# A change to a kernel

A Trainium2 kernel in Tile. Each change is traced through the code before it is run; then its result is given, and at the end why.

## The inputs

The reference program's inputs, by name, type and shape:

~~~text
L0_attn_x: float32 [2, 2048, 256]
L0_attn_ln_gamma: float32 [256]
L0_attn_ln_beta: float32 [256]
L0_attn_W_in: float32 [1024, 256]
L0_attn_conv_w: float32 [512, 1, 4]
L0_attn_conv_b: float32 [512]
L0_attn_W_out: float32 [256, 512]
L0_attn_A: float32 [16, 16]
L0_attn_Bm: float32 [16, 512]
L0_attn_Cm: float32 [16, 512]
L0_ffn_Wq: float32 [256, 512]
L0_ffn_bq: float32 [512]
L0_ffn_bn_gamma: float32 [64]
L0_ffn_bn_beta: float32 [64]
L0_ffn_sub_key0: float32 [32, 32]
L0_ffn_sub_key1: float32 [32, 32]
L0_ffn_expert_down: float32 [256, 256]
L0_ffn_expert_up: float32 [256, 256]
L1_attn_Wq: float32 [256, 256]
L1_attn_bq: float32 [256]
L1_attn_Wk: float32 [256, 256]
L1_attn_bk: float32 [256]
L1_attn_Wv: float32 [256, 256]
L1_attn_bv: float32 [256]
L1_attn_Wo: float32 [256, 256]
L1_attn_bo: float32 [256]
L1_ffn_gate_w: float32 [8, 256]
L1_ffn_gate_b: float32 [8]
L1_ffn_w1: float32 [8, 256, 1024]
L1_ffn_b1: float32 [8, 1024]
L1_ffn_w2: float32 [8, 1024, 256]
L1_ffn_b2: float32 [8, 256]
~~~

## The kernel

This version passes the check below. Parts that the changes do not touch are left out, as marked.

~~~python
from contextlib import ExitStack
import numpy as np
import concourse.bass as bass
import concourse.tile as tile
from concourse import mybir
from concourse._compat import with_exitstack
F32 = mybir.dt.float32
I32 = mybir.dt.int32
AF = mybir.ActivationFunctionType
ALU = mybir.AluOpType
AX = mybir.AxisListType
PSUM = bass.MemoryType.PSUM
DRAM = bass.MemoryType.DRAM
P = 128
B, L, D = 2, 2048, 256
T = B * L
NT = T // P
SW = 512
NST = T // SW
TPS = SW // P
SPB = L // SW
EPS = 1e-5
DI, DS, DC = 512, 16, 4
NI = DI // P
TAU = 4
NBLK = SW // TAU
PERIOD, SLOT = 68.0, 17.0
PLAN = dict(
    n2=-10, n2T=-5.5, v=-0.5, e=3, x0=2.5, c0=7, x1=10, c1=14, x2=17, c2=21,
    x3=22, c3=37, r0=9, r1=12.5, r2=16.5, r3=20, s=25, n1=8, n1T=13, z0=23,
    z1=32, z2=42, z3=48, y0=32, y1=38, y2=44, y3=50, rs=46, o0=59, o1=63.5,
    q0=31, q1=34, q2=41, q3=41, g0=51, g1=61, root0=50, root1=68, root2=85, root3=102,
# ... lines 33 to 35 left out
ZW = 2064
RW = D + 2
NOROW = 1.0 * 2 ** 20
NPC = 2
PH, PQ, PK = 8, 64, 32
PE_N = 256
SENT = -5.0
GONE = -1e30
AH, HD = 16, 16
NG = 2
MASKED = -1e30
LEAD = 20
E, FF, CAP = 8, 1024, 640
NF = FF // P
NC = CAP // P
PP_GAMMA, PP_BETA, PP_CW, PP_CB, PP_BQ, PP_BNG, PP_BNB, PP_RB, PP_QROW, PP_B1 = 0, 2, 4, 20, 24, 28, 29, 30, 34, 38
PP_N = PP_B1 + E * NF
M_ID, M_TRI, M_ONE, M_MASK, M_AVG, M_SEL = range(6)
# ... lines 54 to 85 left out
):
    nc = tc.nc
    V, S, G, PE = nc.vector, nc.scalar, nc.gpsimd, nc.tensor
    keep = ctx.enter_context(tc.tile_pool(name="keep", bufs=1))
    dram = ctx.enter_context(tc.tile_pool(name="dram", bufs=1, space=DRAM))
    x_t = x.rearrange("b (t p) d -> p (b t) d", p=P)
    out_t = out.rearrange("b (t p) d -> p (b t) d", p=P)
    xr = keep.tile([P, NT, D], F32, name="xr")
    mats = keep.tile([P, 6, P], F32, name="mats")
    pp = keep.tile([P, PP_N], F32, name="pp")
    small = keep.tile([P, 20 + NT], F32, name="small")
    nhalf = keep.tile([P, 64], F32, name="nhalf")
    nc.sync.dma_start(mats, c_mats)
    for st in range(NST):
# ... lines 100 to 104 left out
    ident = mats[:, M_ID, :]
    def col(c, n=1):
        return pp[:, c:c + n]
    buf = dram.tile([E * CAP, RW], F32, name="buf")
    res = dram.tile([T, D], F32, name="res")
    res_t = res.rearrange("(t p) d -> p t d", p=P)
    def transposed(psum_pool, src, dc, tag="tp"):
        ps = psum_pool.tile([P, SW], F32, tag=tag, name="ps_tp")
        for k in range(TPS):
            PE.transpose(ps[:, k * P:(k + 1) * P], src[:, k, dc * P:(dc + 1) * P], ident)
        return ps
    with tc.tile_pool(name="xt", bufs=1) as xt:
        xnT1 = xt.tile([P, 2, T], F32, name="xnT1")
        with ExitStack() as c1:
            wp = c1.enter_context(tc.tile_pool(name="l0_w", bufs=1))
            w_in_sb = wp.tile([P, 2, 2 * DI], F32, name="w_in_sb")
            w_out_sb = wp.tile([P, NI, D], F32, name="w_out_sb")
            wq_sb = wp.tile([P, 2, PH * PQ], F32, name="wq_sb")
            down_sb = wp.tile([P, 2, PE_N], F32, name="down_sb")
            up_sb = wp.tile([P, 2, D], F32, name="up_sb")
            gate_sb = wp.tile([P, 2, E], F32, name="gate_sb")
            gb = wp.tile([P, E], F32, name="gb")
            bo_b = wp.tile([P, D], F32, name="bo_b")
            cpad = wp.tile([P, TAU, DI], F32, name="cpad")
            bw = wp.tile([P, 2, 32], F32, name="bw")
            lt = wp.tile([P, P], F32, name="lt")
            tt = wp.tile([DS, TAU, 32], F32, name="tt")
            pw = wp.tile([DS, 12, DS], F32, name="pw")
            dg = wp.tile([P, NPC, DC, P], F32, name="dg")
            kb = wp.tile([P, P], F32, name="kb")
            bn_a = wp.tile([P, 1], F32, name="bn_a")
            bn_b = wp.tile([P, NI], F32, name="bn_b")
            cnt = wp.tile([P, E], F32, name="cnt")
            s1 = wp.tile([P, NT], F32, name="s1")
            b1 = wp.tile([P, NT], F32, name="b1")
            s1p = wp.tile([P, NT], F32, name="s1p")
            s2 = wp.tile([P, NT], F32, name="s2")
            b2n = wp.tile([P, NT], F32, name="b2n")
            halo, carry = [], []
            for b in range(B):
                halo.append(wp.tile([P, NI, DC - 1], F32, name=f"halo{b}"))
                carry.append(wp.tile([DS, 1], F32, name=f"carry{b}"))
            with ExitStack() as c0:
                wk = c0.enter_context(tc.tile_pool(name="s_k", bufs=1))
                ps1 = c0.enter_context(tc.tile_pool(name="s_p1", bufs=1, space=PSUM))
                ps2 = c0.enter_context(tc.tile_pool(name="s_p2", bufs=2, space=PSUM))
                an = wk.tile([DS, 10, DS], F32, name="an")
                at = wk.tile([DS, 10, DS], F32, name="at")
                wx_sb = wk.tile([P, NI, D], F32, name="wx_sb")
                bt_sb = wk.tile([P, NI, DS], F32, name="bt_sb")
# ... lines 155 to 160 left out
                G.memset(cpad, 0.0)
                for i in range(TAU):
                    g = 32 * (TAU - 1 - i)
                    nc.scalar.dma_start(cpad[g:g + DS, i, :], cm)
# ... lines 165 to 173 left out
                G.memset(cnt, 0.0)
# ... lines 175 to 181 left out
                for i in range(2):
                    xg.append(wk.tile([P, TPS, D + 1], F32, name=f"xg{i}"))
                    G.memset(xg[i][:, :, D:], 1.0)
                psg = ps1.tile([P, D + 1], F32, name="ps_g0")
                psh = ps1.tile([P, P + 1], F32, name="ps_g1")
                mv = wk.tile([P, NT, 2], F32, name="mv")
                def gather_rows(st):
                    ts = slice(st * TPS, (st + 1) * TPS)
                    m, v = mv[:, ts, 0], mv[:, ts, 1]
                    stats = wk.tile([P, TPS, 6], F32, name="ln_stats", bufs=2)
# ... lines 192 to 204 left out
                    r2 = wk.tile([P, TPS], F32, name="r2", bufs=2)
# ... lines 206 to 217 left out
                def small_mm(lhsT, rhs, dst):
                    ps = ps2.tile([P, SW], F32, tag="h", name="ps_h")
                    n = rhs.free_size()
                    PE.matmul(ps[:DS, :n], lhsT, rhs, start=True, stop=True)
                    V.tensor_copy(dst, ps[:DS, :n])
                def flat(a):
                    return a.rearrange("p a b -> p (a b)")
                def powers():
                    t4 = wk.tile([DS, TAU, 32], F32, name="t4")
                    id32 = wk.tile([DS, 32], F32, name="id32")
# ... lines 228 to 245 left out
                    ps = ps1.tile([P, SW], F32, tag="mm", name="ps_mm")
# ... lines 247 to 255 left out
                    ps = ps1.tile([P, SW], F32, tag="mm", name="ps_mm")
# ... lines 257 to 274 left out
                kn = wk.tile([P, P], F32, name="kn")
                kt = wk.tile([P, P], F32, name="kt")
                k2 = wk.tile([P, 1], F32, name="k2")
# ... lines 278 to 285 left out
                ps = ps1.tile([P, SW], F32, tag="mm", name="ps_mm")
                PE.transpose(ps[:, :P], kn, ident)
                V.tensor_copy(kb, ps[:, :P])
                gm = wk.tile([P, 2, D + 1], F32, name="gm")
                V.tensor_scalar(gm[:, 0, :], psg, 1.0 / T, None, ALU.mult)
                V.tensor_scalar(gm[:, 1, P:], psh, 1.0 / T, None, ALU.mult)
                ps = ps1.tile([P, SW], F32, tag="mm", name="ps_mm")
                PE.transpose(ps[:, :P], gm[:, 0, P:D], ident)
                V.tensor_copy(gm[:, 1, 0:P], ps[:, :P])
                wgw = wk.tile([P, 2, PH * PQ], F32, name="wgw")
                for o in range(2):
                    ps = ps2.tile([P, SW], F32, tag="h", name="ps_gw")
# ... lines 298 to 302 left out
                psm = ps1.tile([P, 2 * NI], F32, tag="st", name="ps_st")
# ... lines 304 to 314 left out
                mq = wk.tile([P, 2 * NI], F32, name="mq")
                acc1 = wk.tile([P, 4], F32, name="acc1")
                dev = wk.tile([P, NI], F32, name="dev")
# ... lines 318 to 323 left out
                ps = ps1.tile([P, 2 * NI], F32, tag="st", name="ps_st")
                PE.matmul(ps[:, 0:1], mats[:, M_AVG, :], acc1[:, 0:1], start=True, stop=True)
                mean = wk.tile([P, 1], F32, name="mean")
# ... lines 327 to 331 left out
                ps = ps1.tile([P, 2 * NI], F32, tag="st", name="ps_st")
# ... lines 333 to 340 left out
            wk = c1.enter_context(tc.tile_pool(name="l0_k", bufs=1))
            ps1 = c1.enter_context(tc.tile_pool(name="l0_p1", bufs=1, space=PSUM))
            ps2 = c1.enter_context(tc.tile_pool(name="l0_p2", bufs=2, space=PSUM))
            NG16 = PH * 2
            sc2 = []
            for i in range(2):
                sc2.append(wk.tile([P, NG16, PK + 4], F32, name=f"sc{i}"))
                G.memset(sc2[i], SENT)
            ones4 = mats[:, M_SEL, 0:4]
            plan = []
            def at(t, f, *args):
                plan.append((t, len(plan), f, args))
            def mamba(st, t0):
                b = st // SPB
                rows = xr[:, st * TPS:(st + 1) * TPS, :]
                h = {}
                def affine(dst, src, k, bias, scale):
                    t = st * TPS + k
                    S.activation(dst[:, k, :], src[:, k, :], AF.Identity, bias=bias[:, t:t + 1], scale=scale[:, t:t + 1])
                def rows_twice(k):
                    if k == 0:
                        h["xn2"] = wk.tile([P, TPS, D], F32, tag="xn", name="xn2")
                        h["xn2T"] = wk.tile([P, 2, SW], F32, name="xn2T")
                    affine(h["xn2"], rows, k, b2n, s2)
                def rows_twice_turned(dc):
                    h["tp"] = transposed(ps1, h["xn2"], dc)
                def rows_twice_taken(dc):
                    S.activation(
                        h["xn2T"][:, dc, :], h["tp"], AF.Identity, bias=col(PP_BETA + dc), scale=col(PP_GAMMA + dc)
                    )
                def rows_once(k):
                    if k == 0:
                        h["xn"] = wk.tile([P, TPS, D], F32, tag="xn", name="xn")
                        xnTs[st] = wk.tile([P, 2, SW], F32, name="xnT")
                    affine(h["xn"], rows, k, b1, s1)
                def rows_once_turned(dc):
                    h["tp"] = transposed(ps1, h["xn"], dc)
                def rows_once_taken(dc):
                    S.copy(xnTs[st][:, dc, :], h["tp"])
                def inputs():
                    pv = h["pv"] = ps1.tile([P, SW], F32, tag="sm", name="ps_v")
                    for dc in range(2):
                        for i in range(TAU):
                            g = 32 * (TAU - 1 - i)
                            PE.matmul(
                                pv[g:g + 32, 0:NBLK], bw[:, dc, :], h["xn2T"][:, dc, i::TAU],
                                start=(dc == 0), stop=(dc == 1),
                            )
                def inputs_taken():
                    h["v"] = wk.tile([P, NBLK], F32, name="v_sb")
                    V.tensor_copy(h["v"], h["pv"][:, 0:NBLK])
                    h["xc"] = wk.tile([P, NI, SW], F32, name="xc")
                def proj(m):
                    ps = ps2.tile([P, SW], F32, tag="mm", name="ps_mm")
                    for dc in range(2):
                        PE.matmul(
                            ps, w_in_sb[:, dc, m * P:(m + 1) * P], h["xn2T"][:, dc], start=(dc == 0), stop=(dc == 1)
                        )
                    return ps
                def x_part(m):
                    xp = h["xp", m] = wk.tile([P, DC - 1 + SW], F32, name="xp", bufs=2)
                    h["xps", m] = proj(m)
                    S.copy(xp[:, 0:DC - 1], halo[b][:, m, :])
                def x_taken(m):
                    xp = h["xp", m]
                    S.copy(xp[:, DC - 1:], h["xps", m])
                    S.copy(halo[b][:, m, :], xp[:, SW:])
                def conv_pe(m):
                    ps = h["cp", m] = ps1.tile([P, SW], F32, tag="y", name="ps_c")
                    xp = h["xp", m]
                    for k in range(DC):
                        PE.matmul(ps, dg[:, m, k, :], xp[:, k:k + SW], start=(k == 0), stop=(k == DC - 1))
                def conv_pe_gate(m):
                    S.activation(h["xc"][:, m, :], h["cp", m], AF.Sigmoid, bias=col(PP_CB + m))
                def conv_pe_end(m):
                    xc = h["xc"][:, m, :]
                    V.scalar_tensor_tensor(xc, h["cp", m], col(PP_CB + m), xc, ALU.add, ALU.mult)
                def conv_dve(m, k):
                    w = PP_CW + DC * m
                    xp = h["xp", m]
                    if k == 0:
                        acc = h["acc", m] = wk.tile([P, SW], F32, name="acc", bufs=2)
                        V.tensor_scalar(acc, xp[:, DC - 1:], col(w + DC - 1), col(PP_CB + m), ALU.mult, ALU.add)
                    else:
                        acc = h["acc", m]
                        V.scalar_tensor_tensor(acc, xp[:, k - 1:k - 1 + SW], col(w + k - 1), acc, ALU.mult, ALU.add)
                def conv_dve_gate(m):
                    S.activation(h["xc"][:, m, :], h["acc", m], AF.Sigmoid)
                def conv_dve_end(m):
                    G.tensor_tensor(h["xc"][:, m, :], h["acc", m], h["xc"][:, m, :], ALU.mult)
                def ends():
                    h["sm"] = ps1.tile([P, SW], F32, tag="sm", name="ps_e")
                    PE.matmul(h["sm"][:DS, 0:NBLK], lt[:, 0:DS], h["v"], start=True, stop=True)
                def ends_taken():
                    hx = h["hx"] = wk.tile([DS, NBLK + 1], F32, name="hx")
                    V.tensor_copy(hx[:, 0:1], carry[b])
                    V.tensor_copy(hx[:, 1:], h["sm"][:DS, 0:NBLK])
                def scan_round(r):
                    d, n, hx = 4 ** r, NBLK + 1, h["hx"]
                    ps = h["sm"] = ps1.tile([P, SW], F32, tag="sm", name="ps_h")
                    js = [j for j in (1, 2, 3) if j * d < n]
                    for j in js:
                        PE.matmul(
                            ps[:DS, j * d:n], pw[:, 3 * r + j - 1, :], hx[:, 0:n - j * d],
                            start=(j == 1), stop=(j == js[-1]),
                        )
                def scan_added(r):
                    d, n, hx = 4 ** r, NBLK + 1, h["hx"]
                    V.tensor_tensor(hx[:, d:], hx[:, d:], h["sm"][:DS, d:n], ALU.add)
                    if r == 3:
                        V.tensor_copy(carry[b], hx[:, NBLK:])
                def states():
                    hx = h["hx"]
                    ps = h["sm"] = ps1.tile([P, SW], F32, tag="sm", name="ps_s")
                    PE.matmul(ps[:, 0:NBLK], lt, h["v"], start=True, stop=False)
                    PE.matmul(
                        ps[:, 0:NBLK], tt.rearrange("p a b -> p (a b)"), hx[:, 0:NBLK], start=False, stop=True
                    )
                def states_taken():
                    h["s"] = wk.tile([P, NBLK], F32, name="s_sb")
                    V.tensor_copy(h["s"], h["sm"][:, 0:NBLK])
                def z_part(m):
                    h["zps", m] = proj(NI + m)
                def z_gate(m):
                    h["sz", m] = wk.tile([P, SW], F32, name="sz", bufs=2)
                    S.activation(h["sz", m], h["zps", m], AF.Sigmoid)
                def y_part(m):
                    ps = h["y", m] = ps1.tile([P, TAU, NBLK], F32, tag="y", name="ps_y")
                    for i in range(TAU):
                        PE.matmul(ps[:, i, :], cpad[:, i, m * P:(m + 1) * P], h["s"], start=True, stop=True)
                def y_end(m):
                    xc = h["xc"][:, m, :]
                    y3 = xc.rearrange("p (k i) -> p k i", i=TAU)
                    V.tensor_tensor(y3, h["y", m].rearrange("p i k -> p k i"), y3, ALU.add)
                def y_gate(m):
                    xc = h["xc"][:, m, :]
                    G.tensor_tensor(xc, xc, h["sz", m], ALU.mult)
                def rows_sum(k):
                    affine(rows, rows, k, b1, s1p)
                def out(n):
                    ps = h["o", n] = ps2.tile([P, 2, D], F32, tag="mm", name="ps_o")
                    for k in range(2):
                        c0 = (2 * n + k) * P
                        for m in range(NI):
                            PE.matmul(
                                ps[:, k, :], h["xc"][:, m, c0:c0 + P], w_out_sb[:, m, :],
                                start=(m == 0), stop=(m == NI - 1),
                            )
                def out_end(n):
                    V.tensor_tensor(rows[:, 2 * n:2 * n + 2, :], rows[:, 2 * n:2 * n + 2, :], h["o", n], ALU.add)
                def go(name, f, *args, add=0.0):
                    at(t0 + PLAN[name] + add, f, *args)
# ... lines 493 to 503 left out
                for m in range(NI):
                    go(f"x{m}", x_part, m)
                    go(f"x{m}", x_taken, m, add=2)
                    if m < NPC:
                        go(f"c{m}", conv_pe, m)
                        go(f"c{m}", conv_pe_gate, m, add=4)
                        go(f"c{m}", conv_pe_end, m, add=5.2)
                    else:
# ... lines 512 to 514 left out
                        go(f"c{m}", conv_dve_end, m, add=6.2)
# ... lines 516 to 532 left out
            def experts(st, t0):
# ... lines 534 to 536 left out
                def queries(m):
                    if m == 0:
                        h["qn"] = wk.tile([P, NI, SW], F32, name="qn", bufs=2)
                    ps = h["qps", m] = ps2.tile([P, SW], F32, tag="q", name="ps_q")
                    for dc in range(2):
                        PE.matmul(
                            ps, wq_sb[:, dc, m * P:(m + 1) * P], xnTs[st][:, dc, :], start=(dc == 0), stop=(dc == 1)
                        )
                def queries_taken(m):
                    ps = h["qps", m]
                    h["sq", m] = wk.tile([P, SW], F32, name="sq", bufs=2)
                    S.activation(h["sq", m], ps, AF.Square, bias=bn_b[:, m:m + 1], scale=bn_a)
                    S.activation(h["qn"][:, m, :], ps, AF.Identity, bias=bn_b[:, m:m + 1], scale=bn_a)
                def norms(m):
                    if m == 0:
                        h["psn"] = ps1.tile([P, TPS, NG16], F32, tag="ms", name="ps_ms")
                    sq = h.pop(("sq", m))
                    for k in range(TPS):
                        PE.matmul(
                            h["psn"][:, k, 4 * m:4 * m + 4], sq[:, k * P:(k + 1) * P], ones4, start=True, stop=True
                        )
                def norms_end():
                    h["rn"] = wk.tile([P, TPS, NG16], F32, name="rn")
                    V.tensor_scalar(h["rn"], h["psn"], 1e-24, None, ALU.max)
                def norms_root(k):
                    G.tensor_tensor(h["rn"][:, k, :], h["rn"][:, k, :], nhalf[:, :NG16], ALU.pow)
                def gelus(ec):
                    if ec == 0:
                        h["gl"] = wk.tile([P, 2, SW], F32, name="gl", bufs=2)
                    ps = h["gps", ec] = ps2.tile([P, SW], F32, tag="q", name="ps_q")
                    for dc in range(2):
                        PE.matmul(
                            ps, down_sb[:, dc, ec * P:(ec + 1) * P], xnTs[st][:, dc, :], start=(dc == 0), stop=(dc == 1)
                        )
                def gelus_taken(ec):
                    S.activation(h["gl"][:, ec, :], h["gps", ec], AF.Gelu)
                def cosines(k):
                    ps = h["sc", k] = ps2.tile([P, SW], F32, tag="q", name="ps_q")
                    for m in range(NI):
                        PE.matmul(
                            ps[:, m * P:(m + 1) * P], h["qn"][:, m, k * P:(k + 1) * P], kb, start=True, stop=True
                        )
                def cosines_end(k):
                    V.tensor_tensor(
                        sc2[k % 2][:, :, 0:PK],
                        h["sc", k].rearrange("p (g k) -> p g k", k=PK),
                        h["rn"][:, k, :].unsqueeze(2).to_broadcast([P, NG16, PK]),
                        ALU.mult,
                    )
                def largest(k, n):
                    if n == 0:
                        h["m8"] = wk.tile([P, NG16, 8], F32, name="m8", bufs=2)
                    for g in range(4 * n, 4 * n + 4):
                        V.max(h["m8"][:, g, :], sc2[k % 2][:, g, 0:PK])
                    if n == 3:
                        V.memset(h["m8"][:, :, 4:8], SENT)
                def exponentials(k):
                    h["ex"] = wk.tile([P, NG16, PK], F32, name="ex", bufs=2)
                    h["e8"] = wk.tile([P, NG16, 4], F32, name="e8", bufs=2)
                    h["mr"] = wk.tile([P, NG16, PK + 4], F32, name="mr", bufs=2)
                    S.activation(h["ex"], sc2[k % 2][:, :, 0:PK], AF.Exp)
                    S.activation(h["e8"], h["m8"][:, :, 0:4], AF.Exp)
                def replaced(k, n):
                    for g in range(4 * n, 4 * n + 4):
                        V.match_replace(
                            out=h["mr"][:, g, :], in_to_replace=h["m8"][:, g, :], in_values=sc2[k % 2][:, g, :],
                            imm_value=GONE,
                        )
                def weights(k):
                    ex = h["ex"]
                    V.scalar_tensor_tensor(ex, h["mr"][:, :, 0:PK], GONE / 10, ex, ALU.is_lt, ALU.mult)
                    sums = wk.tile([P, NG16], F32, name="sums", bufs=2)
                    V.tensor_reduce(sums, h["e8"], AX.X, ALU.add)
                    V.reciprocal(sums, sums)
                    h["e4"] = e4 = ex.rearrange("p (g z) k -> p g z k", z=2)
                    r2 = sums.rearrange("p (g z) -> p g z", z=2)
                    t1 = wk.tile([P, PH], F32, name="t1", bufs=2)
                    h["tail"] = wk.tile([P, 1], F32, name="tail", bufs=2)
                    V.tensor_reduce(t1, e4[:, :, 0, 8:], AX.X, ALU.add)
                    V.tensor_tensor(t1, t1, r2[:, :, 0], ALU.mult)
                    V.tensor_reduce(h["tail"], t1, AX.X, ALU.add)
                    h["e0"] = wk.tile([P, PH, 8], F32, name="e0", bufs=2)
                    V.tensor_tensor(r2[:, :, 0], r2[:, :, 0], r2[:, :, 1], ALU.mult)
                    V.tensor_tensor(
                        h["e0"], e4[:, :, 0, 0:8], r2[:, :, 0].unsqueeze(2).to_broadcast([P, PH, 8]), ALU.mult
                    )
                def products(k, n):
                    hs = slice(n * PH // 2, (n + 1) * PH // 2)
                    prod = wk.tile([P, PH // 2, 8, PK], F32, name="prod", bufs=4)
                    V.tensor_tensor(
                        prod,
                        h["e0"][:, hs, :].unsqueeze(3).to_broadcast([P, PH // 2, 8, PK]),
                        h["e4"][:, hs, 1, :].unsqueeze(2).to_broadcast([P, PH // 2, 8, PK]),
                        ALU.mult,
                    )
                    h["pf", k, n] = prod.rearrange("p h a b -> p h (a b)")
                def folded(k):
                    pf = h["pf", k, 0]
                    G.tensor_tensor(pf, pf, h["pf", k, 1], ALU.add)
                    G.tensor_tensor(pf[:, 0:2], pf[:, 0:2], pf[:, 2:4], ALU.add)
                    G.tensor_tensor(pf[:, 0, PE_N - 1:], pf[:, 0, PE_N - 1:], h["tail"], ALU.add)
                def pairs_turned(k):
                    ps = h["pt", k] = ps2.tile([P, 2, P], F32, tag="q", name="ps_q")
                    for ec in range(2):
                        for n in range(2):
                            PE.matmul(
                                ps[:, ec, :], h["pf", k, 0][:, n, ec * P:(ec + 1) * P], ident,
                                start=(n == 0), stop=(n == 1),
                            )
                def pairs_end(k):
                    here = slice(k * P, (k + 1) * P)
                    if k % 2 == 0:
                        h["cT"] = wk.tile([P, 2, 2 * P], F32, name="cT", bufs=2)
                    V.tensor_tensor(h["cT"][:, :, (k % 2) * P:(k % 2 + 1) * P], h["pt", k], h["gl"][:, :, here], ALU.mult)
                def up(n):
                    ps = h["up", n] = ps2.tile([P, 2, D], F32, tag="q", name="ps_o")
                    for k in range(2):
                        for ec in range(2):
                            PE.matmul(
                                ps[:, k, :], h["cT"][:, ec, k * P:(k + 1) * P], up_sb[:, ec, :], start=(ec == 0), stop=(ec == 1)
                            )
                def up_end(n):
                    V.tensor_tensor(rows[:, 2 * n:2 * n + 2, :], rows[:, 2 * n:2 * n + 2, :], h["up", n], ALU.add)
                    if n == 0:
                        h["stats"] = wk.tile([P, TPS, 6], F32, name="ln_stats")
                        h["lm"] = wk.tile([P, TPS, 2], F32, name="ln_mv")
                    for k in range(2 * n, 2 * n + 2):
                        V.bn_stats(h["stats"][:, k, :], rows[:, k, :])
                        V.bn_aggr(h["lm"][:, k, :], h["stats"][:, k, :])
                def scales():
                    ls = h["ls"] = wk.tile([P, 2, TPS], F32, name="ln_s")
                    lm = h["lm"]
                    G.tensor_scalar(ls[:, 0, :], lm[:, :, 1], EPS, None, ALU.add)
                    G.tensor_tensor(ls[:, 0, :], ls[:, 0, :], nhalf[:, :TPS], ALU.pow)
                    G.tensor_tensor(ls[:, 1, :], lm[:, :, 0], ls[:, 0, :], ALU.mult)
                    G.tensor_scalar(ls[:, 1, :], ls[:, 1, :], -1.0, None, ALU.mult)
                def normalised(k):
                    if k == 0:
                        h["xn1"] = wk.tile([P, TPS, RW], F32, name="xn1")
                    ls = h["ls"]
                    S.activation(
                        h["xn1"][:, k, 0:D], rows[:, k, :], AF.Identity, bias=ls[:, 1, k:k + 1], scale=ls[:, 0, k:k + 1]
                    )
                def with_bias():
                    G.tensor_tensor(rows, rows, bo_b.unsqueeze(1).to_broadcast([P, TPS, D]), ALU.add)
                def normalised_turned(dc):
                    h["tp"] = transposed(ps1, h["xn1"], dc)
                def normalised_taken(dc):
                    S.copy(xnT1[:, dc, tok], h["tp"])
                def gates():
                    h["pg"] = ps1.tile([P, TPS, E], F32, tag="ms", name="ps_ms")
                    for k in range(TPS):
                        c0 = st * SW + k * P
                        for dc in range(2):
                            PE.matmul(
                                h["pg"][:, k, :], xnT1[:, dc, c0:c0 + P], gate_sb[:, dc, :],
                                start=(dc == 0), stop=(dc == 1),
                            )
                def over_e(a):
                    return a.unsqueeze(2).to_broadcast([P, TPS, E])
                def over_t(a):
                    return a.unsqueeze(1).to_broadcast([P, TPS, E])
                def chosen():
                    lg = wk.tile([P, TPS, E], F32, name="lg")
                    r1 = wk.tile([P, TPS], F32, name="r1")
                    oh = h["oh"] = wk.tile([P, TPS, E], F32, name="oh")
                    el = h["el"] = wk.tile([P, TPS, E], F32, name="el")
                    V.tensor_tensor(lg, h["pg"], over_t(gb), ALU.add)
                    V.tensor_reduce(r1, lg, AX.X, ALU.max)
                    V.tensor_tensor(el, lg, over_e(r1), ALU.subtract)
                    V.tensor_tensor(oh, lg, over_e(r1), ALU.is_equal)
                    V.tensor_tensor(oh, oh, over_t(small[:, 0:E]), ALU.mult)
                    V.tensor_reduce(r1, oh, AX.X, ALU.max)
                    V.tensor_tensor(oh, oh, over_e(r1), ALU.is_equal)
                def chosen_exp():
                    S.activation(h["el"], h["el"], AF.Exp)
                def counted():
                    pc = h["pc"] = ps1.tile([P, 2, TPS, E], F32, tag="ms", name="ps_ms")
                    oh_f = h["oh"].rearrange("p k e -> p (k e)")
                    for n, m in enumerate((M_TRI, M_ONE)):
                        PE.matmul(pc[:, n].rearrange("p k e -> p (k e)"), mats[:, m, :], oh_f, start=True, stop=True)
                def placed(n):
                    pc, oh = h["pc"], h["oh"]
                    if n == 0:
                        tp = h["tp"] = wk.tile([P, TPS], F32, name="tp")
                        V.tensor_reduce(tp, h["el"], AX.X, ALU.add)
                        V.reciprocal(tp, tp)
                        base = h["base"] = wk.tile([P, TPS, E], F32, name="base")
                        for k in range(TPS):
                            V.tensor_copy(base[:, k, :], cnt)
                            V.tensor_tensor(cnt, cnt, pc[:, 1, k, :], ALU.add)
                        V.tensor_tensor(base, base, pc[:, 0], ALU.add)
                        return
                    base, tp = h["base"], h["tp"]
                    kp = wk.tile([P, TPS, E], F32, name="kp")
                    V.tensor_scalar(kp, base, float(CAP), None, ALU.is_lt)
# ... lines 733 to 735 left out
                    kept = wk.tile([P, TPS], F32, name="kept")
                    slot = wk.tile([P, TPS], F32, name="slot")
# ... lines 738 to 743 left out
                    slot_s = h["slot_s"] = wk.tile([P, TPS], I32, name="slot_s", bufs=2)
                    V.tensor_copy(slot_s, slot)
                def sent(k):
                    G.indirect_dma_start(
                        buf, bass.IndirectOffsetOnAxis(ap=h["slot_s"][:, k:k + 1], axis=0), h["xn1"][:, k, :], None,
                        bounds_check=E * CAP - 1, oob_is_err=False,
                    )
                def go(name, f, *args, add=0.0):
                    at(t0 + PLAN[name] + add, f, *args)
                for m in range(NI):
                    go(f"q{m}", queries, m)
                    go(f"q{m}", queries_taken, m, add=2)
                    go(f"q{m}", norms, m, add=4.2)
                go("q3", norms_end, add=6)
# ... lines 758 to 760 left out
                for k in range(TPS):
                    t = SLOT * k
                    go(f"root{k}", norms_root, k)
# ... lines 764 to 769 left out
                    go("tile", weights, k, add=t + 8.5)
# ... lines 771 to 797 left out
            ET = mybir.EngineType
# ... lines 799 to 801 left out
        with ExitStack() as c3:
            wp = c3.enter_context(tc.tile_pool(name="a_w", bufs=1))
            wk = c3.enter_context(tc.tile_pool(name="a_k", bufs=1))
            ps_m = c3.enter_context(tc.tile_pool(name="a_m", bufs=7, space=PSUM))
            ps1 = c3.enter_context(tc.tile_pool(name="a_1", bufs=1, space=PSUM))
            wr_sb = wp.tile([P, 2, 4, P], F32, name="wr_sb")
            wv_sb = wp.tile([P, 2, D], F32, name="wv_sb")
            wo_sb = wp.tile([P, NG, D], F32, name="wo_sb")
            bv_b = wp.tile([P, D], F32, name="bv_b")
# ... lines 811 to 816 left out
            NKT = L // P
            VW = 8 * (HD + 1) + 15
            units = [(b, g, z) for b in range(B) for g in range(NG) for z in range(2)]
            NU = len(units)
            scores_of = [(qb, kt) for qb in range(SPB) for kt in range(TPS * (qb + 1))]
            SPU = len(scores_of)
# ... lines 823 to 833 left out
            def bank(shape):
                return ps_m.tile(shape, F32, tag="p1", name="ps_p1")
            qk_d = dram.tile([B, 2, 2, P, L], F32, name="qk_d")
            held = [[wp.tile([P, L], F32, name=f"{rows}{n}") for rows in ("qT", "kT")] for n in range(3)]
            def prepared(n):
                G.memset(held[n][0], 0.0)
                G.memset(held[n][1], 1.0)
            def cleared(u):
                G.memset(held[u % 3][0], 0.0)
            prepared(0)
            mpads = [wp.tile([P, P], F32, name=f"mpad{i}") for i in range(2)]
            for m in mpads:
                G.memset(m, 0.0)
            mask_w = wp.tile([P, SW], F32, name="mask_w")
            G.memset(mask_w, 0.0)
            G.tensor_copy(mask_w[:, SW - P:], mats[:, M_MASK, :])
            vas = [wp.tile([P, NKT, VW], F32, name=f"va{i}") for i in range(2)]
            G.memset(vas[0], 1.0)
            va = {(b, g): vas[(b * NG + g) % 2] for b in range(B) for g in range(NG)}
            def project(b, c, i, o):
                here = slice(c * SW, (c + 1) * SW)
                tok = slice(b * L + c * SW, b * L + (c + 1) * SW)
                if (i, o) == (0, 0):
                    rope["tab"] = wk.tile([P, 3, SW], F32, name="tab")
# ... lines 858 to 864 left out
                if o == 0:
                    rope["rot"] = wk.tile([P, 2, SW], F32, name="rot", bufs=2)
                    V.scalar_tensor_tensor(rope["rot"], both, bias, tab[:, 0:2, :], ALU.add, ALU.mult)
                else:
                    rot = rope["rot"]
                    t2 = wk.tile([P, 2, SW], F32, name="t2")
# ... lines 871 to 873 left out
            def fetch(u, c0, c1):
                b, g, z = units[u]
                here = slice(c0 * SW, c1 * SW)
                for i, d in enumerate((qT, kT)):
                    d[u] = held[u % 3][i]
                    for j in range(4):
                        r = (4 * g + j) * HD
                        nc.sync.dma_start(d[u][32 * j:32 * j + HD, here], qk_d[b, i, z, r:r + HD, here])
# ... lines 882 to 898 left out
            def largest(n, j):
                u, (qt, kc) = n // SPU, largest_of[n % SPU]
                nk = qt // TPS + 1
                if (u, qt) not in mx:
                    mx[u, qt] = wk.tile([P, 4, SPB], F32, name="mx", bufs=12)
# ... lines 904 to 922 left out
            def into_queries(u, qb):
                ps = bank([P, SW])
                PE.transpose(ps[:, 0:P], mpads[(u * SPB + qb) % 2], ident)
                for k in range(TPS):
                    c0 = qb * SW + k * P
                    to = qT[u][:, c0:c0 + P]
                    V.scalar_tensor_tensor(to, ps[:, 0:P], col(PP_QROW + k), to, ALU.mult, ALU.add)
            def scores(n, j):
# ... lines 931 to 938 left out
                p = pt[n, j] = wk.tile([P, SW], F32, name="pt", bufs=8)
# ... lines 940 to 945 left out
            def weighted(n, half):
# ... lines 947 to 950 left out
                if kt == half == 0:
                    av[u, qb] = ps1.tile([P, SW], F32, tag="av", name="ps_av")
# ... lines 953 to 961 left out
            def taken(u, qb):
                av_sb[u, qb] = wk.tile([P, SW], F32, name="av_sb", bufs=2)
                S.copy(av_sb[u, qb], av.pop((u, qb)))
            def divided(u, qb):
                b, g, z = units[u]
                if z == 0 and qb == 0:
                    ctx_sb[b, g] = wk.tile([P, NKT, 2, 4 * HD], F32, name="ctx_sb")
# ... lines 969 to 972 left out
                rd = wk.tile([P, TPS, 4], F32, name="rd", bufs=2)
# ... lines 974 to 980 left out
            def turned(u, qb):
                b, g, z = units[u]
                ps = bank([P, SW])
                for k in range(TPS):
                    PE.transpose(
                        ps[:, k * P:(k + 1) * P],
                        ctx_sb[b, g][:, qb * TPS + k].rearrange("p z d -> p (z d)"), ident,
                    )
                cT[u, qb] = wk.tile([P, SW], F32, name="cT")
                S.copy(cT[u, qb], ps)
# ... lines 991 to 1005 left out
            def after(step, f, *args):
                more.setdefault(step, []).append((f, args))
# ... lines 1008 to 1040 left out
            ET = mybir.EngineType
# ... lines 1042 to 1054 left out
    with ExitStack() as c4:
        wa = c4.enter_context(tc.tile_pool(name="e_a", bufs=2, reuse_waits="tile"))
        wp = c4.enter_context(tc.tile_pool(name="e_w", bufs=2, reuse_waits="tile"))
        wk = c4.enter_context(tc.tile_pool(name="e_k", bufs=2, reuse_waits="tile"))
        ps2 = c4.enter_context(tc.tile_pool(name="e_p", bufs=2, space=PSUM, reuse_waits="tile"))
        HC = CAP // 2
        out_r = out.rearrange("b l d -> (b l) d")
        ld = {}
        def loaded(e):
            xe = wa.tile([P, NC, RW], F32, name="xe")
            nc.sync.dma_start(xe, buf[e * CAP:(e + 1) * CAP, :].rearrange("(c p) d -> p c d", p=P))
            w1_sb = wa.tile([P, 2, FF], F32, name="w1_sb")
            nc.sync.dma_start(w1_sb, w1[e].rearrange("(c p) f -> p c f", p=P))
            w2_sb = wp.tile([P, NF, D], F32, name="w2_sb")
            nc.sync.dma_start(w2_sb, w2[e].rearrange("(c p) d -> p c d", p=P))
            row = wk.tile([P, NC], I32, name="row")
            V.tensor_scalar(row, xe[:, :, D + 1], NOROW, None, ALU.add)
            rs = wk.tile([P, NC, D], F32, name="rs")
# ... lines 1073 to 1078 left out
        b2_b = wp.tile([P, E, D], F32, name="b2_b", bufs=1)
        loaded(0)
        nc.scalar.dma_start(b2_b.rearrange("p e d -> p (e d)"), b2.rearrange("e d -> (e d)").partition_broadcast(P))
        for e in range(E):
            xe, w1_sb, w2_sb, row, rs = ld.pop(e)
            xeT = wk.tile([P, 2, CAP], F32, name="xeT")
            for dc in range(2):
                for c0, n in ((0, 4), (4, 1)):
                    ps = ps2.tile([P, SW], F32, tag="tp", name="ps_tp")
# ... lines 1088 to 1090 left out
            hT = wk.tile([P, NF, CAP], F32, name="hT")
            for f in range(NF):
                ps = ps2.tile([P, 2, SW], F32, tag="h", name="ps_h")
# ... lines 1094 to 1105 left out
            for c in range(NC):
                ps = ps2.tile([P, D], F32, tag="eo", name="ps_eo")
# ... lines 1108 to 1111 left out
                eo = wk.tile([P, D], F32, name="eo", bufs=6)
# ... lines 1113 to 1122 left out
    mats = np.zeros((P, 6, P), f)
# ... lines 1124 to 1139 left out
def _by_unit(a):
    a = a.reshape(a.shape[:-1] + (2, NG, 4 * HD))
    return np.swapaxes(a, -3, -2).reshape(a.shape[:-3] + (D,))
def _layout(i):
    f = np.float32
    mats, small, tab = _constants()
# ... lines 1146 to 1151 left out
    pp[:, PP_BNG] = np.tile(i["L0_ffn_bn_gamma"], 2)
    pp[:, PP_BNB] = np.tile(i["L0_ffn_bn_beta"], 2)
# ... lines 1154 to 1169 left out
        cm=i["L0_attn_Cm"],
# ... lines 1171 to 1191 left out
def kernel(**inputs):
# ... lines 1193 to 1196 left out
    for name, a in _layout({k: np.asarray(v) for k, v in inputs.items()}).items():
        a = np.ascontiguousarray(a)
        arrays[f"in_{name}"] = a
        args[name] = nc.dram_tensor(f"in_{name}", a.shape, mybir.dt.from_np(a.dtype), kind="ExternalInput").ap()
    args["out"] = nc.dram_tensor("out_x", (B, L, D), F32, kind="ExternalOutput").ap()
# ... lines 1202 to 1206 left out
~~~

## The check

Each version is built for the chip and then run in the instruction-level simulator with its race detector on. The run must end, and the outputs must be finite and agree with the reference within bounds. A version can fail by a data race, a semaphore race, a deadlock, NaN or inf, wrong values, a read of memory that it has not written, or a refusal by the build. The simulator fills memory that was never written with NaN and refuses most reads of bytes that still belong to an earlier tile. Tile gives a tile its slot at its first write; tiles of one tag take their slots in the order in which the code first writes them, while other ready work may be reordered; a deadlock over slots is found when the kernel is built. The race detector takes semaphore waits and drains, with what follows from them, as order. Queue order serves between TensorE's matmuls and transposes, except in the row-tile case below; on another engine it does not order a compute instruction's write after an earlier compute instruction's read, whatever the distance. It also counts as data races, when nothing orders them, two engines on one PSUM bank and 32-partition quadrant, reads included; two matmuls from different row tiles of one tiling mode into one bank and quadrant; and two Pool instructions in which different Q7 cores both read or both write the same 16 partitions, the cores being counted from each operand's start partition. A wait on an engine's compute instruction covers its earlier compute instructions. Most reads of SBUF or PSUM bytes last written under another tensor's name are refused, padding included.

## Change 1, to the kernel above

~~~diff
--- before.py
+++ after.py
@@ -27,9 +27,9 @@
 PERIOD, SLOT = 68.0, 17.0
 PLAN = dict(
     n2=-10, n2T=-5.5, v=-0.5, e=3, x0=2.5, c0=7, x1=10, c1=14, x2=17, c2=21,
-    x3=22, c3=37, r0=9, r1=12.5, r2=16.5, r3=20, s=25, n1=8, n1T=13, z0=23,
-    z1=32, z2=42, z3=48, y0=32, y1=38, y2=44, y3=50, rs=46, o0=59, o1=63.5,
-    q0=31, q1=34, q2=41, q3=41, g0=51, g1=61, root0=50, root1=68, root2=85, root3=102,
+    x3=22, c3=28, r0=9, r1=12.5, r2=16.5, r3=20, s=25, n1=8, n1T=13, z0=23,
+    z1=32, z2=42, z3=48, y0=35.5, y1=40, y2=45, y3=50, rs=46, o0=59, o1=63.5,
+    q0=31, q1=34, q2=41, q3=41, g0=51, g1=61, norm=44,
     tile=57, turn=81, up=101.5, ls=145, xn1=151.5, bo=158, xn1T=156.5, gate=162, choose=171, count=185,
     place=193, sent0=198, sent1=205, sent2=206, sent3=212,
 )
@@ -125,7 +125,7 @@
             gate_sb = wp.tile([P, 2, E], F32, name="gate_sb")
             gb = wp.tile([P, E], F32, name="gb")
             bo_b = wp.tile([P, D], F32, name="bo_b")
-            cpad = wp.tile([P, TAU, DI], F32, name="cpad")
+            crep = wp.tile([P, DI], F32, name="crep")
             bw = wp.tile([P, 2, 32], F32, name="bw")
             lt = wp.tile([P, P], F32, name="lt")
             tt = wp.tile([DS, TAU, 32], F32, name="tt")
@@ -134,7 +134,7 @@
             kb = wp.tile([P, P], F32, name="kb")
             bn_a = wp.tile([P, 1], F32, name="bn_a")
             bn_b = wp.tile([P, NI], F32, name="bn_b")
-            cnt = wp.tile([P, E], F32, name="cnt")
+            cnt = [wp.tile([P, TPS, E], F32, name=f"cnt{i}") for i in range(2)]
             s1 = wp.tile([P, NT], F32, name="s1")
             b1 = wp.tile([P, NT], F32, name="b1")
             s1p = wp.tile([P, NT], F32, name="s1p")
@@ -158,10 +158,9 @@
                 nc.scalar.dma_start(bt_sb, bm_tr.rearrange("(c p) s -> p c s", p=P))
                 nc.scalar.dma_start(wq_sb, wq0.rearrange("(c p) e -> p c e", p=P))
                 nc.scalar.dma_start(w_in_sb, w_in.rearrange("(c p) e -> p c e", p=P))
-                G.memset(cpad, 0.0)
+                G.memset(crep, 0.0)
                 for i in range(TAU):
-                    g = 32 * (TAU - 1 - i)
-                    nc.scalar.dma_start(cpad[g:g + DS, i, :], cm)
+                    nc.scalar.dma_start(crep[32 * i:32 * i + DS, :], cm)
                 nc.scalar.dma_start(w_out_sb, w_out.rearrange("(c p) e -> p c e", p=P))
                 nc.scalar.dma_start(down_sb, e_down.rearrange("(c p) e -> p c e", p=P))
                 nc.scalar.dma_start(up_sb, e_up.rearrange("(c p) d -> p c d", p=P))
@@ -171,7 +170,7 @@
                 G.memset(bw, 0.0)
                 G.memset(lt, 0.0)
                 G.memset(tt, 0.0)
-                G.memset(cnt, 0.0)
+                G.memset(cnt[1], 0.0)
                 for b in range(B):
                     G.memset(halo[b], 0.0)
                     G.memset(carry[b], 0.0)
@@ -346,7 +345,11 @@
             for i in range(2):
                 sc2.append(wk.tile([P, NG16, PK + 4], F32, name=f"sc{i}"))
                 G.memset(sc2[i], SENT)
-            ones4 = mats[:, M_SEL, 0:4]
+            sx = []
+            for i in range(2):
+                sx.append(wk.tile([P, NBLK, TAU], F32, name=f"sx{i}"))
+                G.memset(sx[i], 0.0)
+            ones32 = mats[:, M_SEL, 0:32]
             plan = []
             def at(t, f, *args):
                 plan.append((t, len(plan), f, args))
@@ -411,23 +414,18 @@
                     for k in range(DC):
                         PE.matmul(ps, dg[:, m, k, :], xp[:, k:k + SW], start=(k == 0), stop=(k == DC - 1))
                 def conv_pe_gate(m):
-                    S.activation(h["xc"][:, m, :], h["cp", m], AF.Sigmoid, bias=col(PP_CB + m))
-                def conv_pe_end(m):
-                    xc = h["xc"][:, m, :]
-                    V.scalar_tensor_tensor(xc, h["cp", m], col(PP_CB + m), xc, ALU.add, ALU.mult)
+                    S.activation(h["xc"][:, m, :], h["cp", m], AF.Silu, bias=col(PP_CB + m))
                 def conv_dve(m, k):
                     w = PP_CW + DC * m
                     xp = h["xp", m]
                     if k == 0:
-                        acc = h["acc", m] = wk.tile([P, SW], F32, name="acc", bufs=2)
+                        acc = h["acc", m] = ps1.tile([P, SW], F32, tag="y", name="ps_c")
                         V.tensor_scalar(acc, xp[:, DC - 1:], col(w + DC - 1), col(PP_CB + m), ALU.mult, ALU.add)
                     else:
                         acc = h["acc", m]
                         V.scalar_tensor_tensor(acc, xp[:, k - 1:k - 1 + SW], col(w + k - 1), acc, ALU.mult, ALU.add)
                 def conv_dve_gate(m):
-                    S.activation(h["xc"][:, m, :], h["acc", m], AF.Sigmoid)
-                def conv_dve_end(m):
-                    G.tensor_tensor(h["xc"][:, m, :], h["acc", m], h["xc"][:, m, :], ALU.mult)
+                    S.activation(h["xc"][:, m, :], h["acc", m], AF.Silu)
                 def ends():
                     h["sm"] = ps1.tile([P, SW], F32, tag="sm", name="ps_e")
                     PE.matmul(h["sm"][:DS, 0:NBLK], lt[:, 0:DS], h["v"], start=True, stop=True)
@@ -457,21 +455,23 @@
                         ps[:, 0:NBLK], tt.rearrange("p a b -> p (a b)"), hx[:, 0:NBLK], start=False, stop=True
                     )
                 def states_taken():
-                    h["s"] = wk.tile([P, NBLK], F32, name="s_sb")
-                    V.tensor_copy(h["s"], h["sm"][:, 0:NBLK])
+                    h["s"] = sx[st % 2]
+                    for i in range(TAU):
+                        g = 32 * (TAU - 1 - i)
+                        V.tensor_copy(sx[st % 2][g:g + 32, :, i], h["sm"][g:g + 32, 0:NBLK])
                 def z_part(m):
                     h["zps", m] = proj(NI + m)
                 def z_gate(m):
                     h["sz", m] = wk.tile([P, SW], F32, name="sz", bufs=2)
                     S.activation(h["sz", m], h["zps", m], AF.Sigmoid)
                 def y_part(m):
-                    ps = h["y", m] = ps1.tile([P, TAU, NBLK], F32, tag="y", name="ps_y")
-                    for i in range(TAU):
-                        PE.matmul(ps[:, i, :], cpad[:, i, m * P:(m + 1) * P], h["s"], start=True, stop=True)
+                    ps = h["y", m] = ps1.tile([P, SW], F32, tag="y", name="ps_y")
+                    PE.matmul(
+                        ps, crep[:, m * P:(m + 1) * P], h["s"].rearrange("p k i -> p (k i)"), start=True, stop=True
+                    )
                 def y_end(m):
                     xc = h["xc"][:, m, :]
-                    y3 = xc.rearrange("p (k i) -> p k i", i=TAU)
-                    V.tensor_tensor(y3, h["y", m].rearrange("p i k -> p k i"), y3, ALU.add)
+                    V.tensor_tensor(xc, h["y", m], xc, ALU.add)
                 def y_gate(m):
                     xc = h["xc"][:, m, :]
                     G.tensor_tensor(xc, xc, h["sz", m], ALU.mult)
@@ -507,12 +507,10 @@
                     if m < NPC:
                         go(f"c{m}", conv_pe, m)
                         go(f"c{m}", conv_pe_gate, m, add=4)
-                        go(f"c{m}", conv_pe_end, m, add=5.2)
                     else:
                         for k in range(DC):
                             go(f"c{m}", conv_dve, m, k, add=1.2 * k)
                         go(f"c{m}", conv_dve_gate, m, add=5)
-                        go(f"c{m}", conv_dve_end, m, add=6.2)
                 go("e", ends)
                 go("e", ends_taken, add=1)
                 for r in range(4):
@@ -544,22 +542,27 @@
                         )
                 def queries_taken(m):
                     ps = h["qps", m]
-                    h["sq", m] = wk.tile([P, SW], F32, name="sq", bufs=2)
+                    h["sq", m] = wk.tile([P, SW], F32, name="sq", bufs=4)
                     S.activation(h["sq", m], ps, AF.Square, bias=bn_b[:, m:m + 1], scale=bn_a)
                     S.activation(h["qn"][:, m, :], ps, AF.Identity, bias=bn_b[:, m:m + 1], scale=bn_a)
-                def norms(m):
-                    if m == 0:
-                        h["psn"] = ps1.tile([P, TPS, NG16], F32, tag="ms", name="ps_ms")
-                    sq = h.pop(("sq", m))
+                def norms():
+                    ps = h["psn"] = ps2.tile([P, SW], F32, tag="q", name="ps_q")
+                    for m in range(NI):
+                        PE.matmul(ps[32 * m:32 * m + 32, :], ones32, h.pop(("sq", m)), start=True, stop=True)
+                def norms_root():
+                    h["nt"] = wk.tile([P, SW], F32, name="nt")
+                    S.activation(h["nt"], h["psn"], AF.Sqrt)
+                def norms_turned():
+                    ps = h["psn"] = ps1.tile([P, TPS, P], F32, tag="ms", name="ps_ms")
                     for k in range(TPS):
-                        PE.matmul(
-                            h["psn"][:, k, 4 * m:4 * m + 4], sq[:, k * P:(k + 1) * P], ones4, start=True, stop=True
-                        )
+                        PE.transpose(ps[:, k, :], h["nt"][:, k * P:(k + 1) * P], ident)
                 def norms_end():
-                    h["rn"] = wk.tile([P, TPS, NG16], F32, name="rn")
-                    V.tensor_scalar(h["rn"], h["psn"], 1e-24, None, ALU.max)
-                def norms_root(k):
-                    G.tensor_tensor(h["rn"][:, k, :], h["rn"][:, k, :], nhalf[:, :NG16], ALU.pow)
+                    rn = h["rn"] = wk.tile([P, TPS, NG16], F32, name="rn")
+                    V.tensor_scalar(
+                        rn.rearrange("p k (m g) -> p k m g", g=4),
+                        h["psn"].rearrange("p k (m r) -> p k m r", r=32)[:, :, :, 0:4], 1e-12, None, ALU.max,
+                    )
+                    V.reciprocal(rn, rn)
                 def gelus(ec):
                     if ec == 0:
                         h["gl"] = wk.tile([P, 2, SW], F32, name="gl", bufs=2)
@@ -596,6 +599,10 @@
                     h["mr"] = wk.tile([P, NG16, PK + 4], F32, name="mr", bufs=2)
                     S.activation(h["ex"], sc2[k % 2][:, :, 0:PK], AF.Exp)
                     S.activation(h["e8"], h["m8"][:, :, 0:4], AF.Exp)
+                def left(k):
+                    S.activation(h["mr"], h["mr"], AF.Exp)
+                def chosen_left(k):
+                    G.tensor_tensor(h["ex"], h["ex"], h["mr"][:, :, 0:PK], ALU.subtract)
                 def replaced(k, n):
                     for g in range(4 * n, 4 * n + 4):
                         V.match_replace(
@@ -604,7 +611,6 @@
                         )
                 def weights(k):
                     ex = h["ex"]
-                    V.scalar_tensor_tensor(ex, h["mr"][:, :, 0:PK], GONE / 10, ex, ALU.is_lt, ALU.mult)
                     sums = wk.tile([P, NG16], F32, name="sums", bufs=2)
                     V.tensor_reduce(sums, h["e8"], AX.X, ALU.add)
                     V.reciprocal(sums, sums)
@@ -721,11 +727,13 @@
                         tp = h["tp"] = wk.tile([P, TPS], F32, name="tp")
                         V.tensor_reduce(tp, h["el"], AX.X, ALU.add)
                         V.reciprocal(tp, tp)
+                        run, last = cnt[st % 2], cnt[(st + 1) % 2][:, TPS - 1, :]
                         base = h["base"] = wk.tile([P, TPS, E], F32, name="base")
                         for k in range(TPS):
-                            V.tensor_copy(base[:, k, :], cnt)
-                            V.tensor_tensor(cnt, cnt, pc[:, 1, k, :], ALU.add)
-                        V.tensor_tensor(base, base, pc[:, 0], ALU.add)
+                            V.tensor_tensor(run[:, k, :], pc[:, 1, k, :], last, ALU.add)
+                            last = run[:, k, :]
+                        V.tensor_tensor(base[:, 0, :], pc[:, 0, 0, :], cnt[(st + 1) % 2][:, TPS - 1, :], ALU.add)
+                        V.tensor_tensor(base[:, 1:, :], pc[:, 0, 1:, :], run[:, 0:TPS - 1, :], ALU.add)
                         return
                     base, tp = h["base"], h["tp"]
                     kp = wk.tile([P, TPS, E], F32, name="kp")
@@ -753,21 +761,24 @@
                 for m in range(NI):
                     go(f"q{m}", queries, m)
                     go(f"q{m}", queries_taken, m, add=2)
-                    go(f"q{m}", norms, m, add=4.2)
-                go("q3", norms_end, add=6)
+                go("norm", norms)
+                go("norm", norms_root, add=1.5)
+                go("norm", norms_turned, add=2.8)
+                go("norm", norms_end, add=4)
                 for ec in range(2):
                     go(f"g{ec}", gelus, ec)
                     go(f"g{ec}", gelus_taken, ec, add=2)
                 for k in range(TPS):
                     t = SLOT * k
-                    go(f"root{k}", norms_root, k)
                     go("tile", cosines, k, add=t - 3)
                     go("tile", cosines_end, k, add=t)
                     for n in range(4):
                         go("tile", largest, k, n, add=t + 0.8 + 0.7 * n)
                         go("tile", replaced, k, n, add=t + 4.0 + n)
                     go("tile", exponentials, k, add=t + 3.7)
-                    go("tile", weights, k, add=t + 8.5)
+                    go("tile", left, k, add=t + 8.2)
+                    go("tile", chosen_left, k, add=t + 8.4)
+                    go("tile", weights, k, add=t + 10)
                     go("tile", products, k, 0, add=t + 10.5)
                     go("tile", products, k, 1, add=t + 12)
                     go("tile", folded, k, add=t + 13.5)
~~~

### Trace

1. Hunks in order.
 - PLAN: c3 37→28, y0/y1/y2 32/38/44→35.5/40/45; `root0..3` dropped, `norm=44` added.
 - `cpad` [P,4,512] becomes `crep` [P,512]; its memset and four DMAs change.
 - `cnt` becomes two [P,4,8] tiles; only `cnt[1]` is zeroed.
 - `sx` (two [P,128,4]) is new and zeroed; `ones4` becomes `ones32`.
 - Convolution: Silu replaces Sigmoid plus multiply; the DVE accumulator moves to PSUM tag "y".
 - `states_taken` scatters into `sx`; `y_part` is one matmul; `y_end` is contiguous.
 - `sq` bufs 2→4; norms become column-tiled matmuls in tag "q", Sqrt, transposes in tag "ms", max and reciprocal.
 - `left`/`chosen_left` replace the mask in `weights`.
 - `placed(0)` takes running counts from `cnt`; the schedule of norms and weights is edited.

2. `crep`. `G.memset(crep, 0.0)` covers all 128 partitions, then `crep[32 * i:32 * i + DS, :]` takes `cm` (16 by 512) at partitions 0, 32, 64, 96. Rows 16..31 of each quadrant stay zero. Every byte is written before `y_part`, and Tile orders memset, DMA and matmul.

3. `sx` and y. Does the single matmul still select the right step? NBLK = 512/4 = 128. For i=0, g=96: `sx[96:128, :, 0]` takes `sm[96:128, 0:128]`; for i=3, g=0. Column (k,i) is non-zero only in quadrant 3-i. Summing against `crep` yields cm·s for step i alone, since each quadrant carries the same `cm`. The old `cpad[g:g+DS, i, :]` gave the same product. Rows g+16..g+31 of `sx` may hold values, but `states` writes all 128 partitions of `sm` and `crep` is zero there. Column index 4k+i is the token order that the old `y3` view `(k i)` imposed, so the plain add in `y_end` is right.

4. `sx` reuse. st=0 uses slot 0, st=1 slot 1, st=7 slot 1. Columns off the diagonal were zeroed by Pool and never rewritten, because each copy hits the same (quadrant, i). The write for st=2 after the matmul reads of st=0 is a WAR on a tracked tile, so Tile emits the wait. Each copy has one input, with output in the same quadrant; the two-SBUF-input hazard of the Trainium skill's VectorE page does not arise.

5. Tag "y", one bank. Tiles are written at c0=7 (gate 11), c1=14 (gate 18), c2=21 (DVE 21 to 24.6, gate 26), c3=28 (31.6, gate 33), then y0=35.5. Each gate precedes the next first write in program order. Next period's c0 is at 75, y3 at 50. Could y0→y1 (4.5 apart) overlap `y_end`? The offset of `y_end` lies in lines 516–532, left out; the old spacing was 6. y_end would need an offset above 4.5 to cause trouble. That remains unseen, not shown as a fault. `sz` (2 bufs) depends likewise: z2=42 needs `y_gate(0)` after 35.5, z3=48 needs `y_gate(1)` after 40; the margins exceed six units.

6. DVE accumulator in PSUM. `V.scalar_tensor_tensor(acc, xp[...], col(..), acc, ...)` has one PSUM tensor input (`acc`), one SBUF input, and a 4-byte output. The Trainium skill's PSUM page allows one PSUM tensor input and requires 4-byte writes, so both hold. The former Pool read of `acc` (`conv_dve_end`) is gone, which matters because Pool cannot reach PSUM. `xp` for m=3 is completed by `x_taken` at 24, before c3=28.

7. Silu. For m<2, `Silu(cp + cb)` equals the removed (cp+cb)·sigmoid(cp+cb). For m≥2 the bias was added at k=0, so `Silu(acc)` matches. The ScalarE page lists Silu among the functions; how the simulator evaluates it is not visible. No remaining line refers to the removed functions among those printed.

8. Norms matmuls. `ps[32*m:32*m+32, :]` with `ones32` [128,32] and sq [128,512]: m=0 writes partitions 0..31, m=3 writes 96..127. All have K=128 from partition 0, so one row tile and four column tiles in distinct quadrants; first_mm clears one bank × quadrant each, so nothing else is lost. Are all 128 partitions written before Sqrt? Yes, by the four. `M_SEL` columns 4:32 come from `_constants`, partly left out, but `mats = np.zeros((P, 6, P), f)` is loaded whole, so they are written; rows 4..31 of a quadrant are not used later. Even unknown non-zero entries there would affect only discarded rows, unless they were negative enough to give Sqrt a negative sum; a selector gives no sign of that.

9. Norms after Sqrt. `norms_root` (45.5) reads the "q" tile before `norms_turned` (46.8) rebinds `h["psn"]`. Transposes write [128 tokens,128] per k, 4·128·4 = 2048 bytes, one bank. Column 32m+g is group g of chunk m; the view `(m r)` sliced 0:4 lands in `rn` index 4m+g, as the old `4 * m:4 * m + 4`. max(sqrt(n),1e-12) then reciprocal equals max(n,1e-24)^-0.5. The pattern is three free dims (4,4,4), with step 1 partition. End at 48 precedes `cosines_end` at 57.

10. Slots. `sq` needs four live tiles until 44; bufs=4, next stage writes at 99+2. Tag "q": q2 and q3 at 41 are taken at 43; norms at 44 is released by 45.5; modulo 68, the older stage's cosines k=3 fall at 37–40 and `pairs_turned` k=2 at 47. No writer precedes, in program order, the release it needs. Tag "ms": gate 162 is read by 171; norms of stage st+2 use 182.8–184; count is at 185. The order closes, with one unit of slack.

11. Selection. `replaced` writes all 36 columns of each of 16 groups at 4..7; `left` at 8.2 takes Exp in place; GONE=-1e30 gives 0 and a kept value x gives exp(x). `chosen_left` computes exp(x)-exp(x)=0 for the unchosen and exp(x)-0 for the chosen, with the same function on identical bits. This reproduces the former `is_lt` mask. All operands are in SBUF, so Pool may run it, and both inputs and output start at partition 0, so no cross-core sharing. `weights` at 10 precedes `products` at 10.5.

12. Counts. st=0: `last`=cnt[1][:,3,:]=0; run[0]=n0, run[3]=n0+..+n3; base[0]=tri0+0, base[1:]=tri+run[0:3]. st=1 reads cnt[0][:,3,:] and writes cnt[1]. `cnt[0]` is written before any read. Each op has one PSUM input. Of the rest of `placed`, 733–735 and 738–743 are unseen.

13. Space: sx +4 KiB, nt +2, sq +4, acc −4, cpad→crep −6, s_sb −0.5, cnt a little more. Growth is about nil. PSUM remains tags tp, sm, y, ms plus mm and q twice, which is eight banks.

14. Weighing. No fault is met in the printed lines. The riskiest new access is the four quadrant copies into `sx` feeding one matmul, closed by `G.memset(sx[i], 0.0)` and the fixed (quadrant, i) placement. Residual risk lies in the unseen `y_end` offsets and in Silu support. The forecast is a pass.

Verdict before the run: it passes the check (chance of passing: 82 in 100).

### Result

The version passed the check.

## Why change 1 passed

A near version deadlocked:

~~~text
DeadlockException: Deadlock detected!
Tile ps_y_780 (needed by I-781, InstMatmult from kernel.py::474) is waiting for a slot of tag 'y' of pool 'l0_p1' (bufs=1); all of that tag's slots are held by ps_c_778.
If the tiles on a line above must be live at the same time, raise bufs= for their tag or give some of them another tag.
  line 1220, in kernel: with tile.TileContext(nc) as tc:
~~~

From that version to this one:

~~~diff
--- before.py
+++ after.py
@@ -28,7 +28,7 @@
 PLAN = dict(
     n2=-10, n2T=-5.5, v=-0.5, e=3, x0=2.5, c0=7, x1=10, c1=14, x2=17, c2=21,
-    x3=22, c3=37, r0=9, r1=12.5, r2=16.5, r3=20, s=25, n1=8, n1T=13, z0=23,
-    z1=32, z2=42, z3=48, y0=32, y1=38, y2=44, y3=50, rs=46, o0=59, o1=63.5,
-    q0=31, q1=34, q2=41, q3=41, g0=51, g1=61, norm=45,
+    x3=22, c3=28, r0=9, r1=12.5, r2=16.5, r3=20, s=25, n1=8, n1T=13, z0=23,
+    z1=32, z2=42, z3=48, y0=35.5, y1=40, y2=45, y3=50, rs=46, o0=59, o1=63.5,
+    q0=31, q1=34, q2=41, q3=41, g0=51, g1=61, norm=44,
     tile=57, turn=81, up=101.5, ls=145, xn1=151.5, bo=158, xn1T=156.5, gate=162, choose=171, count=185,
     place=193, sent0=198, sent1=205, sent2=206, sent3=212,
@@ -415,8 +415,5 @@
                         PE.matmul(ps, dg[:, m, k, :], xp[:, k:k + SW], start=(k == 0), stop=(k == DC - 1))
                 def conv_pe_gate(m):
-                    S.activation(h["xc"][:, m, :], h["cp", m], AF.Sigmoid, bias=col(PP_CB + m))
-                def conv_pe_end(m):
-                    xc = h["xc"][:, m, :]
-                    V.scalar_tensor_tensor(xc, h["cp", m], col(PP_CB + m), xc, ALU.add, ALU.mult)
+                    S.activation(h["xc"][:, m, :], h["cp", m], AF.Silu, bias=col(PP_CB + m))
                 def conv_dve(m, k):
                     w = PP_CW + DC * m
@@ -429,7 +426,5 @@
                         V.scalar_tensor_tensor(acc, xp[:, k - 1:k - 1 + SW], col(w + k - 1), acc, ALU.mult, ALU.add)
                 def conv_dve_gate(m):
-                    S.activation(h["xc"][:, m, :], h["acc", m], AF.Sigmoid)
-                def conv_dve_end(m):
-                    V.tensor_tensor(h["xc"][:, m, :], h["acc", m], h["xc"][:, m, :], ALU.mult)
+                    S.activation(h["xc"][:, m, :], h["acc", m], AF.Silu)
                 def ends():
                     h["sm"] = ps1.tile([P, SW], F32, tag="sm", name="ps_e")
@@ -513,10 +508,8 @@
                         go(f"c{m}", conv_pe, m)
                         go(f"c{m}", conv_pe_gate, m, add=4)
-                        go(f"c{m}", conv_pe_end, m, add=5.2)
                     else:
                         for k in range(DC):
                             go(f"c{m}", conv_dve, m, k, add=1.2 * k)
                         go(f"c{m}", conv_dve_gate, m, add=5)
-                        go(f"c{m}", conv_dve_end, m, add=6.2)
                 go("e", ends)
                 go("e", ends_taken, add=1)
~~~

The weak point is tag "y" of `l0_p1`, which has one slot. The change puts the DVE accumulator there: `acc = h["acc", m] = ps1.tile([P, SW], F32, tag="y", name="ps_c")`. A tile gets its slot at its first write, and tiles of one tag are first written in code order. So planning the last use of each `ps_c` before the next first write is enough to free the slot in time.

The near version kept `c3=37` and `y1=38`. Its c3 tile is first written at 37, but later taps come at 38.2, 39.4 and 40.6, the gate at 42 and `conv_dve_end` at 43.2. `y_part(1)` at 38 needs the slot while those uses still follow it. The message states the rule's outcome: `ps_y_780` waits, and `ps_c_778` holds the only slot. It does not print m; c3 with y1 is likely, and is the only such overlap the printed times show.

Here `c3=28` ends its taps at 31.6 and its gate at 33, before `y0=35.5`; c2's gate at 26 precedes 28. The PLAN line decides: this PLAN with the near version's functions would put c3's `conv_dve_end` at 34.2, still before 35.5 (not run).

In the passing kernel before the change, `c3=37` and `y1=38` were harmless because `acc` lay in SBUF under its own tag.

On a chip. No chip run of this version is shown, and a pass in the simulator leaves that open.

The trace in hindsight. Step 5 decided it: it listed each gate against the next first write, 11/14, 18/21, 26/28 and 33/35.5, which recount correctly. Step 14 ranked the `sx` copies as riskiest, while the near version's run points to tag "y". Steps 5 and 10 rested partly on left-out lines: the offset of `y_end`, and the times of `pairs_turned` and `chosen`. The pass settles, for build and simulator, that `y_end` releases its bank in time, that Silu is accepted and agrees within bounds, and that tag "ms" holds with its one unit of slack.

To carry over. When an accumulator moves into a PSUM tag with one slot, list every use of each tile in planned order, and check that the last one precedes the next tile's first write under that tag.
